# A change to a kernel

A Trainium2 kernel in raw Bass for eight cores. Each change is traced through the code before it is run; then its result is given, and at the end why.

## The inputs

From the reference program:

~~~python
kernel_name = 'mk_prb_d1_jaxref_2048_e792ce'
def setup_inputs(seed: int = 0):
    np.random.seed(seed)
    _w = jnp.asarray
    def _L0_attn_setup():
        import jax, jax.numpy as jnp
        import numpy as np
        BSZ, T, D, N, R = (2, 2048, 2048, 16, 128)
        key = jax.random.key(seed)
        ks = jax.random.split(key, 5)
        x = jax.random.normal(ks[0], (BSZ, T, D), dtype=jnp.float32)
        W_xproj = jax.random.normal(ks[1], (R + 2 * N, D), dtype=jnp.float32) * 0.02
        W_dt = jax.random.normal(ks[2], (D, R), dtype=jnp.float32) * 0.02
        b_dt = jnp.exp(jax.random.uniform(ks[3], (D,), minval=np.log(0.001), maxval=np.log(0.1)).astype(jnp.float32))
        A_log = jax.random.normal(ks[4], (D, N), dtype=jnp.float32) * 0.01
        D_param = jnp.ones((D,), dtype=jnp.float32)
        return {'x': x, 'W_xproj': W_xproj, 'W_dt': W_dt, 'b_dt': b_dt, 'A_log': A_log, 'D_param': D_param}
    _L0_attn_in = _L0_attn_setup()
    def _L0_ffn_setup():
        import jax, jax.numpy as jnp
        import numpy as np
        @jax.custom_vjp
        def ste_sign(x):
            return jnp.sign(x)
        def _ste_fwd(x):
            return (jnp.sign(x), None)
        def _ste_bwd(_, g):
            return (g,)
        ste_sign.defvjp(_ste_fwd, _ste_bwd)
        D_MODEL = 2048
        D_HIDDEN = 8192
        key = jax.random.key(seed)
        k_x, k_up, k_dn = jax.random.split(key, 3)
        x = jax.random.normal(k_x, (2, 2048, D_MODEL), dtype=jnp.float32)
        up_weight = jax.random.normal(k_up, (D_HIDDEN, D_MODEL), dtype=jnp.float32) * 0.02
        down_weight = jax.random.normal(k_dn, (D_MODEL, D_HIDDEN), dtype=jnp.float32) * 0.02
        up_scale = jnp.ones((D_HIDDEN,), dtype=jnp.float32)
        down_scale = jnp.ones((D_MODEL,), dtype=jnp.float32)
        output_scale = jnp.ones((1,), dtype=jnp.float32)
        return {'x': x, 'up_weight': up_weight, 'down_weight': down_weight, 'up_scale': up_scale, 'down_scale': down_scale, 'output_scale': output_scale}
    _L0_ffn_in = _L0_ffn_setup()
    _d = {
        "L0_attn_x": _L0_attn_in["x"],
        "L0_attn_W_xproj": _L0_attn_in["W_xproj"],
        "L0_attn_W_dt": _L0_attn_in["W_dt"],
        "L0_attn_b_dt": _L0_attn_in["b_dt"],
        "L0_attn_A_log": _L0_attn_in["A_log"],
        "L0_attn_D_param": _L0_attn_in["D_param"],
        "L0_ffn_up_weight": _L0_ffn_in["up_weight"],
        "L0_ffn_down_weight": _L0_ffn_in["down_weight"],
        "L0_ffn_up_scale": _L0_ffn_in["up_scale"],
        "L0_ffn_down_scale": _L0_ffn_in["down_scale"],
        "L0_ffn_output_scale": _L0_ffn_in["output_scale"],
    }
    _x0 = _d["L0_attn_x"]
    _d["L0_attn_x"] = jax.random.normal(jax.random.fold_in(jax.random.key(seed), 1), (16, 2048, 2048), dtype=_x0.dtype)
    del _x0
    return _d
~~~

## The kernel

This version passes the check below. Parts that the changes do not touch are left out, as marked.

~~~python
import numpy as np
import ml_dtypes
from contextlib import ExitStack
import concourse.bass as bass
import concourse.mybir as mybir
from concourse.bass_utils import run_bass_kernel_spmd
F32 = mybir.dt.float32
BF16 = mybir.dt.bfloat16
FP8 = mybir.dt.float8e4
AF = mybir.ActivationFunctionType
ALU = mybir.AluOpType
AX = mybir.AxisListType
B_CORE = 2
T = 2048
D = 2048
N = 16
HID = 8192
TT = 512
NT = (B_CORE * T) // TT
SEQ = T // TT
NDC = D // 128
NJ = HID // 128
UPT = NJ + 64
STEPS = NT * NDC
NPOS = STEPS * N
NU = NT * UPT
NPAIR = NPOS // 2
LB = 3
NWR = 4
NLD = 1
NYR = 11
GAP0 = 2.45
GAP = (NPOS + 12 - UPT * GAP0) / (NU - UPT)
H_LO = -44
H_HI = 2 * NPOS + 160
def unit_pos(m):
    return GAP0 * min(m, UPT) + GAP * max(m - UPT, 0)
def half(pos):
    return max(H_LO, int(np.floor(2 * pos + 1e-6)))
def by_half(positions):
    out = {}
    for i, pos in enumerate(positions):
        out.setdefault(half(pos), []).append(i)
    return out
def is_up(m):
    return m % UPT < NJ
def is_last_down(m):
    return m % UPT >= NJ and (m % UPT - NJ) % 4 == 3
def f_step(m):
    return (m // UPT) * NDC + (m % UPT - NJ) // 4
def bank_uses():
    out, n = [], -1
    for m in range(NU):
        if is_up(m) or (m % UPT - NJ) % 4 == 0:
            n += 1
        out.append(n)
    return out
def f_positions():
    out, pos = [], -100
    for m in range(NU):
        if is_last_down(m):
            pos = max(unit_pos(m) + 4.5, pos + 3)
            out.append(pos)
    return out
def ln_spots(k):
    return [256 * (k - 1) + 96 + 16 * a + b for a in range(8) for b in (7, 11)]
def plan_loads():
    jobs = []
    for k in range(1, NT):
        for i in range(8):
            jobs.append((256 * (k - 1) + 30 + 6 * i, "stat", k, i))
        for j in range(8):
            jobs.append((ln_spots(k)[2 * j] - 2, "norm", k, j))
    for m in range(UPT):
        for hf in range(2):
            jobs.append((unit_pos(m) - 1, "sign", m, hf))
    jobs.sort(key=lambda j: j[0])
    free = [-1000] * (NLD + 5) + [-1000] * 3 + [-190] * 4 + [unit_pos(NJ) + 1] * 4
    until = ([1e9] * NLD + [32 * q + 30 for q in range(5)]
             + [unit_pos(4 * q - 2) for q in (5, 6, 7)]
             + [unit_pos(4 * q - 2) for q in (12, 13, 14, 15)] + [unit_pos(UPT) - 8] * 4)
    turns = [0] * len(free)
    rows = []
    for pos, kind, a, b in jobs:
        e = min((e for e in range(len(free)) if pos < until[e]), key=lambda e: free[e])
        rows.append((kind, a, b, e, turns[e], free[e] + 1, pos))
        turns[e] += 1
        free[e] = pos
    return rows, turns
def carries(k):
    return k % SEQ != SEQ - 1
def carry_no(P):
    k = P // 128
    return 128 * (k - k // SEQ) + P % 128 + 1
def carried(s):
    k = s // NDC
    return NDC * (k - (k + SEQ - 1) // SEQ) + s % NDC + 1
def h0_no(s, n):
    k, c = divmod(s, NDC)
    t = (NDC + 1) * (k - (k + SEQ - 1) // SEQ)
    return t + (c + 2 if c else 1 + (n >= 8))
def s_before(s, n):
    for _ in range(n):
        s -= 1
        while s // NDC % SEQ == 0:
            s -= 1
    return s
def build_nc():
    nc = bass.Bass("TRN2", target_bir_lowering=False, dynamic_dma_scratch_size=2048)
    def dram(name, shape, dt, kind):
        return nc.dram_tensor(name, shape, dt, kind=kind).ap()
# ... lines 112 to 129 left out
    def sb(name, shape, dt):
        return stk.enter_context(nc.sbuf_tensor(name, shape, dt))
    def pst(name, shape, dt):
        return stk.enter_context(nc.psum_tensor(name, shape, dt))
    def sem(name):
        return stk.enter_context(nc.semaphore(name))
    with stk:
        xn = sb("xn", [128, NDC * TT], BF16)
        xs = sb("xs", [128, NDC * 128], BF16)
        bct = sb("bct", [128, 32 * TT], BF16)
        hid = sb("hid", [128, NJ * TT], BF16)
        w_t = sb("w_t", [128, 3 * 2 * TT], F32)
        acc = sb("acc", [128, 2 * 4 * TT], F32)
        Bu = sb("Bu", [128, LB * 2 * TT], F32)
        h0 = sb("h0", [128, 4 * N], F32)
        zero = sb("zero", [128, 2], F32)
        delta = sb("delta", [128, 2 * TT], F32)
        u_t = sb("u", [128, TT], F32)
        xc = sb("xc", [128, 2 * TT], BF16)
        ld = sb("ld", [128, NLD * 1024], F32)
        xnt = sb("xnt", [128, 2 * 512], BF16)
        dx = sb("dx", [128, TT], F32)
        yr = sb("yr", [128, NYR * TT], F32)
        xz = sb("xz", [128, 2 * TT], F32)
        wr = sb("wr", [128, NWR * 2048], FP8)
        wx_sb = sb("wx_sb", [128, NDC * 160], BF16)
        wdt_sb = sb("wdt_sb", [128, D], BF16)
        negA = sb("negA", [128, NDC * N], F32)
        st = sb("st", [128, NDC * N], F32)
        dr = sb("dr", [128, 2 * TT], BF16)
        bc = sb("bc", [32, 128], BF16)
        bdt_sb = sb("bdt_sb", [128, NDC], F32)
        dpar_sb = sb("dpar_sb", [128, NDC], F32)
        usc_sb = sb("usc_sb", [128, NJ], F32)
        dsos = sb("dsos", [128, NDC], F32)
        osc_sb = sb("osc_sb", [128, 1], F32)
        cv_sb = sb("cv_sb", [128, 3], F32)
        idf = sb("idf", [128, 128], F32)
        idb = sb("idb", [128, 128], BF16)
        ln = sb("ln", [128, 64], F32)
        ps_h = pst("ps_h", [128, 4 * 512], F32)
        ps_f = pst("ps_f", [128, 2 * 512], F32)
        ps_m = pst("ps_m", [128, 512], F32)
        ps_z = pst("ps_z", [128, 512], F32)
        ps_tr = ps_m[:, 0:256].bitcast(BF16)
        ps_trs = (ps_tr, ps_z[:, 0:256].bitcast(BF16))
        hidf = hid[:, :].bitcast(F32)
        xnf = xn[:, :].bitcast(F32)
        wx_f, wdt_f = hidf[:, 0:2560], hidf[:, 2560:4608]
        xn_v = xn[:, :].rearrange("p (s c t) -> p s c t", s=4, c=NDC)
        bc0 = yr[0:32, 0:256].bitcast(BF16)
        rows, turns = plan_loads()
        NPL = len(turns)
        place = ([ld[:, i * 1024:(i + 1) * 1024] for i in range(NLD)]
                 + [yr[:, 512 + q * 1024:512 + (q + 1) * 1024] for q in range(5)]
                 + [hidf[:, q * 1024:(q + 1) * 1024] for q in (5, 6, 7, 12, 13, 14, 15)]
                 + [xnf[:, q * 1024:(q + 1) * 1024] for q in range(4)])
        loads_at = by_half([r[5] for r in rows])
        uses_at = by_half([r[6] for r in rows])
        units_at = by_half([unit_pos(m) for m in range(NU)])
        evac_at = by_half([unit_pos(m) + 2.9 for m in range(NU)])
        turn = bank_uses()
        f_pos = f_positions()
        f_trans_at = by_half(f_pos)
        x_load_at = by_half([p - 4.5 for p in f_pos])
        o_add_at = by_half([p + 2.5 for p in f_pos])
        o_store_at = by_half([p + 4.5 for p in f_pos])
        w_store_at = by_half([unit_pos(m) + 0.6 for m in range(UPT)])
        w_load_at = by_half([unit_pos(m + UPT - NWR) + 2.1 for m in range(NU - UPT)])
        xn_load_at = by_half([max(unit_pos((k - 1) * UPT + NJ) + 1, 256 * (k - 1) + 224)
                              if k > 1 else unit_pos(UPT) - 7 for k in range(1, NT)])
        s_x0 = [sem(f"s_x0{i}") for i in range(4)]
        s_cst = sem("s_cst")
        s_ld = [sem(f"s_ld{i}") for i in range(NPL)]
        s_wl = [sem(f"s_wl{i}") for i in range(NWR)]
        s_ws = [sem(f"s_ws{i}") for i in range(NWR)]
        s_xss, s_bs, s_xn = sem("s_xss"), sem("s_bs"), sem("s_xn")
# ... lines 207 to 210 left out
        s_dadd = [sem(f"s_dadd{i}") for i in range(3)]
        s_xT, s_prj, s_dmm, s_mm = sem("s_xT"), sem("s_prj"), sem("s_dmm"), sem("s_mm")
        s_fT = sem("s_fT")
        s_junk, s_xnt, s_dr0 = sem("s_junk"), sem("s_xnt"), sem("s_dr0")
        s_negA, s_ds = sem("s_negA"), sem("s_ds")
# ... lines 216 to 218 left out
        s_dA, s_st, s_relu, s_f = sem("s_dA"), sem("s_st"), sem("s_relu"), sem("s_f")
# ... lines 220 to 226 left out
        s_half, s_quarter, s_y = sem("s_half"), sem("s_quarter"), sem("s_y")
        s_dA0, s_zero, s_h0, s_hs0 = sem("s_dA0"), sem("s_zero"), sem("s_h0"), sem("s_hs0")
        def x0(ts):
            return hidf[:, 8192 + ts * 2048:8192 + (ts + 1) * 2048]
        def wslot(m):
            return wr[:, (m % NWR) * 2048:(m % NWR + 1) * 2048]
        def dslot(s):
            return delta[:, (s % 2) * TT:(s % 2 + 1) * TT]
        def xslot(s):
            return xc[:, (s % 2) * TT:(s % 2 + 1) * TT]
        def yslot(s):
            return yr[:, (s % NYR) * TT:(s % NYR + 1) * TT]
        def zslot(s):
            return xz[:, (s % 2) * TT:(s % 2 + 1) * TT]
        def pair(P):
            row = ps_h[:, (P % 2) * 1024:(P % 2 + 1) * 1024]
            return row, row.rearrange("p (n t) -> p n t", n=2)
        def bslot(P):
            row = Bu[:, (P % LB) * 2 * TT:(P % LB + 1) * 2 * TT]
            return row, row.rearrange("p (n t) -> p n t", n=2)
        def aslot(s):
            return acc[:, (s % 2) * 2048:(s % 2 + 1) * 2048]
        def rows_of(t, s):
            k, c = divmod(s, NDC)
            return t[k * TT:(k + 1) * TT, c * 128:(c + 1) * 128].rearrange(
                "(b p) c -> p b c", p=128)
        def blocks(t):
            return t.rearrange("p (b c) -> p b c", b=4)
        def added(s, n):
            if s < NDC:
                return s_padd, 4 * s + (n - 5) // 2 + 1
            if n == 15:
                return s_padd, 4 * NDC + s - NDC + 1
            i = n // 2 % 3
            if i == 1:
                return s_dadd[1], 16 * (s - NDC + 1)
            return s_dadd[i], 16 * (2 * (s - NDC) + (2 if n >= 11 else 1))
        def freed(s, n):
            return (s_acc0, s + 1) if s < NDC and n >= 12 else added(s, n)
        def used(row):
            kind, a, i = row[:3]
            if kind == "stat":
                return s_junk, 8 + 16 * (a - 1) + 2 * i + 2
            if kind == "norm":
                return s_xnt, 16 * a + 2 * i + 2
            return s_sg, 2 * a + i + 1
        def last_used(e):
            return used([r for r in rows if r[3] == e][-1])
        before = {(r[3], r[4] + 1): used(r) for r in rows}
# ... lines 276 to 281 left out
        def tensor_program():
            pe = nc.tensor
            pe.wait_ge(s_cst, 176)
            for i in range(16):
                ts, g = divmod(i, 4)
                pe.wait_ge(s_xnt, i + 1)
                if i >= 2:
                    pe.wait_ge(s_ev0, i - 1)
                for b in range(4):
                    o = (i % 2) * 512 + b * 128
                    ins = pe.transpose(ps_trs[i % 2][:, b * 128:(b + 1) * 128],
                                       xnt[:, o:o + 128], idb[:, :])
                ins.then_inc(s_xT, 1)
                if g == 3:
                    pe.wait_ge(s_ev0, i + 1)
                    if ts == 0:
                        pe.wait_ge(s_wcast, 1)
                    for lo, hi, o in ((128, 160, 512), (0, 128, 0)):
                        for c in range(NDC):
# ... lines 301 to 305 left out
                        if ts == 3:
                            ins.then_inc(s_prj, 1)
            m_free = z_free = (s_ev0, 16)
            for h in range(H_LO, H_HI):
                s, o = divmod(h + 28, 32)
                if o == 0 and 0 <= s < STEPS:
                    k, c = divmod(s, NDC)
                    if s == 0:
                        pe.wait_ge(s_dr0, 1)
                        pe.wait_ge(s_wcast, 2)
                    elif c == 0:
                        pe.wait_ge(s_drbc, 8 * k)
                    pe.wait_ge(*m_free)
                    pe.matmul(ps_m[:, :], wdt_sb[:, c * 128:(c + 1) * 128],
                              dr[:, (k % 2) * TT:(k % 2 + 1) * TT],
                              start=True, stop=True).then_inc(s_dmm, 1)
                    m_free = (s_sp, s + 1)
                k, o = h // 512 + 1, h % 512 - 192
                if 1 <= k < NT and 0 <= o < 256 and o % 32 in (14, 22):
                    i = o // 32 * 2 + (o % 32 == 22)
                    pe.wait_ge(s_xnt, 16 * k + i + 1)
                    pe.wait_ge(*m_free)
                    for b in range(4):
                        e = (i % 2) * 512 + b * 128
                        ins = pe.transpose(ps_tr[:, b * 128:(b + 1) * 128],
                                           xnt[:, e:e + 128], idb[:, :])
                    ins.then_inc(s_xT, 1)
                    m_free = (s_xs, 16 * (k - 1) + i + 1)
                if 1 <= k < NT and 0 <= o < 256 and o % 64 == 58:
                    ts = o // 64
                    pe.wait_ge(s_xs, 16 * (k - 1) + 4 * ts + 4)
                    pe.wait_ge(*m_free)
                    for lo, hi, at in ((0, 128, 0), (128, 160, 128)):
                        for c in range(NDC):
                            ins = pe.matmul(ps_m[0:hi - lo, at:at + 128],
                                            wx_sb[:, c * 160 + lo:c * 160 + hi],
                                            xs[:, c * 128:(c + 1) * 128],
                                            start=(c == 0), stop=(c == NDC - 1))
                    ins.then_inc(s_prj, 1)
                    m_free = (s_drbc, 8 * (k - 1) + 2 * ts + 2)
                for m in units_at.get(h, ()):
                    k, j = divmod(m, UPT)
                    if k == 0:
                        pe.wait_ge(s_sg, 2 * m + 2)
                    else:
                        pe.wait_ge(s_wl[m % NWR], 16 * ((m - UPT) // NWR + 1))
                    q = (j - NJ) % 4
                    if j < NJ or q == 0:
                        if turn[m] == 0:
                            pe.wait_ge(s_dr0, 1)
                        elif turn[m] == 1:
                            pe.wait_ge(s_bc0, 1)
                        else:
                            pe.wait_ge(*evac[turn[m] - 2])
                    if j == 0 and k:
                        pe.wait_ge(s_xn, 64 * k)
                    if NJ <= j < NJ + 4:
                        pe.wait_ge(s_relu, NJ * k + 16 * q + 16)
                    b = turn[m] % 2
                    for i in range(16):
                        o = (16 * q + i) * TT
                        rhs = xn_v[:, :, i] if j < NJ else hid[:, o:o + TT]
                        ins = pe.matmul(ps_f[:, b * 512:(b + 1) * 512],
                                        wslot(m)[:, i * 128:(i + 1) * 128], rhs,
                                        start=(i == 0 and (j < NJ or q == 0)),
                                        stop=(i == 15 and (j < NJ or q == 3)))
                    ins.then_inc(s_mm, 1)
                for s in f_trans_at.get(h, ()):
                    pe.wait_ge(s_f, s + 1)
                    pe.wait_ge(*z_free)
                    for b in range(4):
                        ins = pe.matmul(ps_z[:, b * 128:(b + 1) * 128],
                                        yslot(s)[:, b * 128:(b + 1) * 128], idf[:, :],
                                        start=True, stop=True, is_transpose=True)
                    ins.then_inc(s_fT, 1)
                    z_free = (s_oadd, s + 1)
        def scalar_program():
            act = nc.scalar
            for to, of in ((idb, idb_d), (cv_sb, cv_d)):
                act.dma_start(to[:, :], of[:, :]).then_inc(s_cst, 16)
            act.dma_start(wx_f, wx_d[:, :]).then_inc(s_cst, 16)
            act.dma_start(wdt_f, wdt_d[:, :]).then_inc(s_cst, 16)
            for to, of in ((negA, alog_d), (bdt_sb, bdt_d), (dpar_sb, dpar_d), (usc_sb, usc_d),
                           (dsos, dsc_d), (osc_sb, osc_d), (idf, idf_d)):
                act.dma_start(to[:, :], of[:, :]).then_inc(s_cst, 16)
            act.add_instruction(mybir.InstLoadActFuncSet(
                name=nc.get_next_instruction_name(), act_func_set_id=6, ins=[], outs=[]))
            act.wait_ge(s_zero, 1)
            def mean_square(k):
                act.wait_ge(s_lnsum, k + 1)
                act.mul(ln[:, 24:28], ln[:, 20:24], -1.0 / D).then_inc(s_lnm, 1)
                act.mul(ln[:, 28:32], ln[:, 16:20], 1.0 / D).then_inc(s_lnm, 1)
                act.wait_ge(s_lnm, 2 * k + 2)
                act.activation(ln[:, 32:36], ln[:, 24:28], AF.Square).then_inc(s_lnm2, 1)
            def rstd(k):
                act.wait_ge(s_lnvar, k + 1)
                act.activation(ln[:, 40:44], ln[:, 36:40], AF.Ln,
                               bias=cv_sb[:, 0:1]).then_inc(s_lnl, 1)
                act.wait_ge(s_lnl, k + 1)
                act.activation(ln[:, 44:48], ln[:, 40:44], AF.Exp,
                               scale=cv_sb[:, 1:2]).then_inc(s_lnrstd, 1)
            for ts in range(4):
                for hf in range(2):
# ... lines 409 to 420 left out
            for i in range(16):
# ... lines 422 to 428 left out
                if i == 1:
                    act.activation(negA[:, :], negA[:, :], AF.Exp).then_inc(s_negA, 1)
                    act.wait_ge(s_negA, 1)
                    act.mul(negA[:, :], negA[:, :], cv_sb[:, 2:3]).then_inc(s_negA, 1)
                    act.mul(dsos[:, :], dsos[:, :], osc_sb[:, 0:1]).then_inc(s_ds, 1)
                    act.wait_ge(s_negA, 2)
                    act.wait_ge(s_ds, 1)
            act.wait_ge(s_prj, 2)
            act.copy(dr[:, 0:TT], ps_f[:, 0:512]).then_inc(s_dr0, 1)
            for h in range(H_LO, H_HI):
                s, o = divmod(h + 21, 32)
                if o == 0 and 0 <= s < STEPS:
# ... lines 441 to 448 left out
                    if s // NDC % SEQ:
# ... lines 450 to 452 left out
                        act.activation(h0[:, (s % 2) * N:(s % 2 + 1) * N],
                                       negA[:, c * N:(c + 1) * N], AF.Exp,
                                       scale=dslot(s)[:, 0:1]).then_inc(s_dA0, 1)
                k, o = h // 512 + 1, h % 512 - 192
                if 1 <= k < NT and o == -32:
# ... lines 458 to 478 left out
                for r in uses_at.get(h, ()):
# ... lines 480 to 482 left out
                    if kind == "stat":
# ... lines 484 to 489 left out
                        act.activation(xnt[:, 0:1024], buf, AF.Copy,
                                       accum_out=ln[:, 8 + c:9 + c]).then_inc(s_junk, 1)
                    elif kind == "norm":
                        ts = i // 2
                        if i == 0:
                            act.wait_ge(s_lnnmr, a + 1)
                            act.wait_ge(s_junk, 8 + 16 * a)
                        for e in range(2):
                            if i:
                                act.wait_ge(s_xT, 16 * a + 2 * i + e - 1)
                            act.activation(xnt[:, e * 512:(e + 1) * 512],
                                           buf[:, e * 512:(e + 1) * 512], AF.Identity,
                                           scale=ln[:, 44 + ts:45 + ts],
                                           bias=ln[:, 48 + ts:49 + ts]).then_inc(s_xnt, 1)
                    else:
                        if i == 0 and a >= NWR:
                            act.wait_ge(s_mm, a - NWR + 1)
                            act.wait_ge(s_ws[a % NWR], 16 * (a // NWR))
                        act.activation(wslot(a)[:, i * 1024:(i + 1) * 1024], buf, AF.Sign,
                                       saturate=False).then_inc(s_sg, 1)
                s, o = divmod(h - 24, 32)
                if o == 0 and 0 <= s < STEPS:
                    act.wait_ge(s_xc[s % 2], 16 * (s // 2 + 1))
                    if s:
                        act.wait_ge(s_y, s)
                    act.activation(dx[:, :], xslot(s), AF.Identity,
                                   scale=dpar_sb[:, s % NDC:s % NDC + 1]).then_inc(s_dx, 1)
                P, o = divmod(h - 3, 4)
                if o == 0 and 0 <= P < NPOS // 2:
                    if carries(P // 128):
                        col = 2 * P % 256
                        act.wait_ge(s_w, P + 1)
                        act.copy(st[:, col:col + 2], pair(P)[1][:, :, TT - 1]).then_inc(s_st, 1)
                P, o = divmod(h + 5, 4)
                if o == 0 and 0 <= P < NPOS // 2:
                    s, n = divmod(2 * P, N)
                    if n == 0:
                        act.wait_ge(s_delta, s + 1)
# ... lines 528 to 533 left out
                    if s // NDC % SEQ:
# ... lines 535 to 537 left out
                        act.copy(bslot(P)[1][:, :, 0],
                                 h0[:, (2 + s % 2) * N + n:(2 + s % 2) * N + n + 2])
                    else:
                        act.copy(states[:, :, 0], zero[:, :])
                    act.activation(row[:, 1:512], dslot(s)[:, 1:512], AF.Exp,
                                   scale=negA[:, col:col + 1])
                    act.activation(row[:, 513:1024], dslot(s)[:, 1:512], AF.Exp,
                                   scale=negA[:, col + 1:col + 2]).then_inc(s_dA, 1)
                for m in evac_at.get(h, ()):
                    j = m % UPT
                    b = turn[m] % 2
                    if is_up(m):
                        act.wait_ge(s_mm, m + 1)
                        if m == 0:
                            act.wait_ge(s_wcast, 2)
                            act.wait_ge(s_sum0, 8)
                            act.wait_ge(s_xnt, 16)
                        if m in (20, 24, 28):
                            act.wait_ge(*last_used(NLD + m // 4))
                        if m in (48, 52, 56, 60):
                            act.wait_ge(*last_used(NLD + m // 4 - 4))
                        act.activation(hid[:, j * TT:(j + 1) * TT],
                                       ps_f[:, b * 512:(b + 1) * 512], AF.Relu,
                                       scale=usc_sb[:, j:j + 1]).then_inc(s_relu, 1)
        def vector_program():
            dve = nc.vector
            for ts in range(4):
                for hf in range(2):
                    c = ts * 2 + hf
                    if hf == 0:
                        dve.wait_ge(s_x0[ts], 16)
                    dve.reduce_sum(ln[:, 8 + c:9 + c], x0(ts)[:, hf * 1024:(hf + 1) * 1024],
                                   axis=AX.X).then_inc(s_sum0, 1)
            for i in range(16):
                ts, g = divmod(i, 4)
                dve.wait_ge(s_xT, i + 1)
                dve.tensor_copy(xn[:, ts * 2048 + g * 512:ts * 2048 + (g + 1) * 512],
                                ps_trs[i % 2][:, 0:512]).then_inc(s_ev0, 1)
            dve.wait_ge(s_prj, 1)
            dve.tensor_copy(bc0, ps_f[0:32, 512:1024]).then_inc(s_bc0, 1)
            for h in range(H_LO, H_HI):
                P, o = divmod(h, 4)
                if o == 0 and 0 <= P < NPAIR:
                    s, n = divmod(2 * P + 1, N)
                    k, c = divmod(s, NDC)
                    row = pair(P)[0]
                    dve.wait_ge(s_dA, P + 1)
                    dve.wait_ge(s_Bu, P + 1)
                    dve.tensor_tensor_scan(row, row, bslot(P)[0], 0.0,
                                           ALU.mult, ALU.add).then_inc(s_scan, 1)
                    if n % 2:
                        i = n // 2 % 3
                        if n < 4:
                            to = aslot(s)[:, (n - 1) * TT:(n + 1) * TT]
                            if n == 1 and s >= 2:
                                dve.wait_ge(s_quarter, s - 1)
                        else:
                            to = w_t[:, i * 2 * TT:(i + 1) * 2 * TT]
                            if n >= 11:
                                dve.wait_ge(*freed(s, n - 6))
                            elif s:
                                dve.wait_ge(*freed(s - 1, n + 6))
                        if c == 0 and n in (1, 3, 9):
                            if k == 0:
                                dve.wait_ge(s_bct[{1: 1, 3: 3, 9: 5}[n]], 16)
                            elif n != 3:
                                dve.wait_ge(s_bct[{1: 1, 9: 3}[n]], 16 * (k + 1))
                        dve.wait_ge(s_scan, P + 1)
                        dve.tensor_tensor(to, row,
                                          bct[:, (15 + n) * TT:(17 + n) * TT],
                                          ALU.mult).then_inc(s_w, 1)
                s, o = divmod(h - 31, 32)
                if o == 0 and 0 <= s < NDC:
                    dve.wait_ge(s_w, 8 * s + 8)
                    dve.wait_ge(*added(s, 11))
                    dve.tensor_tensor(aslot(s), aslot(s), w_t[:, 0:4 * TT],
                                      ALU.add).then_inc(s_acc0, 1)
                for m in evac_at.get(h, ()):
                    if is_last_down(m):
                        s = f_step(m)
                        c, b = s % NDC, turn[m] % 2
                        dve.wait_ge(s_mm, m + 1)
                        dve.wait_ge(s_y, s + 1)
                        if s == 0:
                            dve.wait_ge(s_ds, 1)
                        dve.scalar_tensor_tensor(yslot(s), ps_f[:, b * 512:(b + 1) * 512],
                                                 dsos[:, c:c + 1], yslot(s),
                                                 ALU.mult, ALU.add).then_inc(s_f, 1)
                for s in o_add_at.get(h, ()):
                    dve.wait_ge(s_fT, s + 1)
                    dve.wait_ge(s_xz[s % 2], 16 * (s // 2 + 1))
                    dve.tensor_tensor(zslot(s), zslot(s), ps_z[:, :],
                                      ALU.add).then_inc(s_oadd, 1)
        def gpsimd_program():
            pool = nc.gpsimd
            def sums(k):
                pool.wait_ge(s_junk, 8 + 16 * k)
                if k == 0:
                    pool.wait_ge(s_sum0, 8)
                a = ln[:, 0:16].rearrange("p (c h) -> p c h", h=2)
                pool.tensor_tensor(ln[:, 16:24], a[:, :, 0], a[:, :, 1],
                                   ALU.add).then_inc(s_lnsum, 1)
            def variance(k):
                pool.wait_ge(s_lnm2, k + 1)
                pool.tensor_tensor(ln[:, 36:40], ln[:, 28:32], ln[:, 32:36],
                                   ALU.subtract).then_inc(s_lnvar, 1)
            def shift(k):
                pool.wait_ge(s_lnrstd, k + 1)
                pool.tensor_tensor(ln[:, 48:52], ln[:, 24:28], ln[:, 44:48],
                                   ALU.mult).then_inc(s_lnnmr, 1)
            pool.memset(zero[:, :], 0.0).then_inc(s_zero, 1)
            sums(0)
# ... lines 650 to 654 left out
            for h in range(H_LO, H_HI):
# ... lines 656 to 663 left out
                if o == 0 and 0 <= s < STEPS:
# ... lines 665 to 668 left out
                    pool.tensor_tensor(u_t[:, :], dslot(s), xslot(s),
                                       ALU.mult).then_inc(s_u, 1)
                P, o = divmod(h + 8, 4)
                if o == 0 and 0 <= P < NPAIR:
# ... lines 673 to 681 left out
                    if k % SEQ and (n == 0 or n == 8 and c == 0):
# ... lines 683 to 692 left out
                        pool.tensor_tensor(u0B, bct[:, :].rearrange(
                            "p (n t) -> p n t", n=2 * N)[:, lo:hi, 0],
                            u_t[:, 0:1].to_broadcast([128, hi - lo]),
                            ALU.mult).then_inc(s_hs0, 1)
                        pool.tensor_tensor(dAst, dAst, st[:, c * N + lo:c * N + hi],
                                           ALU.mult).then_inc(s_hs0, 1)
                        pool.wait_ge(s_hs0, 2 * t)
                        pool.tensor_tensor(u0B, u0B, dAst, ALU.add).then_inc(s_h0, 1)
                    if P >= LB:
                        pool.wait_ge(s_scan, P - LB + 1)
                    x = 1 if k % SEQ else 0
                    pool.tensor_tensor(bslot(P)[1][:, :, x:TT],
                                       u_t[:, :].unsqueeze(1).to_broadcast(
                                           [128, 2, TT])[:, :, x:TT],
                                       bct[:, n * TT:(n + 2) * TT].rearrange(
                                           "p (n t) -> p n t", n=2)[:, :, x:TT],
                                       ALU.mult).then_inc(s_Bu, 1)
                g, o = divmod(h - 1, 2)
                if o == 0 and 0 <= g < NPOS and 4 < g % N < (12 if g < 256 else N) and g % 2:
# ... lines 712 to 719 left out
                    if n < 15 and s >= NDC:
                        pool.dma_start(to, of, accum_op=ALU.add).then_inc(s_dadd[i], 16)
                    else:
                        pool.tensor_tensor(to, to, of, ALU.add).then_inc(s_padd, 1)
                s, o = divmod(h - 41, 32)
                if o == 0 and 0 <= s < STEPS:
                    a = aslot(s)
                    if s < NDC:
                        pool.wait_ge(s_acc0, s + 1)
                    else:
                        pool.wait_ge(*added(s, 13))
                        pool.wait_ge(*added(s, 15))
                    pool.tensor_tensor(a[:, 0:2 * TT], a[:, 0:2 * TT], a[:, 2 * TT:4 * TT],
                                       ALU.add).then_inc(s_half, 1)
                s, o = divmod(h - 45, 32)
                if o == 0 and 0 <= s < STEPS:
                    a = aslot(s)
                    pool.wait_ge(s_half, s + 1)
                    if s == 0:
                        pool.wait_ge(s_bs, 16)
                    if s < NYR and s % 2:
                        pool.wait_ge(*last_used(NLD + s // 2))
                    if s >= NYR:
                        pool.wait_ge(s_fT, s - NYR + 1)
                    pool.tensor_tensor(yslot(s), a[:, 0:TT], a[:, TT:2 * TT],
                                       ALU.add).then_inc(s_quarter, 1)
                s, o = divmod(h - 49, 32)
                if o == 0 and 0 <= s < STEPS:
                    pool.wait_ge(s_quarter, s + 1)
                    pool.wait_ge(s_dx, s + 1)
                    pool.tensor_tensor(yslot(s), yslot(s), dx[:, :],
                                       ALU.add).then_inc(s_y, 1)
        def sync_program():
            sp = nc.sync
            for ts in range(4):
                sp.dma_start(x0(ts), x_d[ts * 128:(ts + 1) * 128, :]).then_inc(s_x0[ts], 16)
            def load_row(r):
                kind, a, i, e, t = rows[r][:5]
                if t:
                    sp.wait_ge(*before[e, t])
                elif e >= NLD + 12:
                    sp.wait_ge(s_mm, NJ)
                elif e >= NLD + 8:
                    sp.wait_ge(s_xnt, 16)
                    sp.wait_ge(s_sum0, 8)
                if kind == "sign":
                    of = w_d[a, :, i * 1024:(i + 1) * 1024]
                else:
                    row = a * TT + (i // 2) * 128
                    of = x_d[row:row + 128, (i % 2) * 1024:(i % 2 + 1) * 1024]
                sp.dma_start(place[e], of).then_inc(s_ld[e], 16)
            for r in loads_at[H_LO]:
                if rows[r][5] < -200:
                    load_row(r)
            for ts in range(4):
                sp.wait_ge(s_ev0, 4 * ts + 4)
                sp.dma_start(scr_x[0, ts], xn[:, ts * 2048:(ts + 1) * 2048]).then_inc(s_xss, 16)
            sp.wait_ge(s_bc0, 1)
            sp.dma_start(scr_bc[0].rearrange("(r t) -> r t", r=32), bc0).then_inc(s_bs, 16)
            def load_bct(k, lo, hi, i):
                sp.dma_start(bct[:, lo * TT:hi * TT],
                             scr_bc[k, lo * TT:hi * TT].partition_broadcast(128)
                             ).then_inc(s_bct[i], 16)
            for h in range(H_LO, H_HI):
                for r in loads_at.get(h, ()):
                    if rows[r][5] >= -200:
                        load_row(r)
                s, o = divmod(h + 33, 32)
                if o == 0 and 0 <= s < STEPS:
                    k, c = divmod(s, NDC)
                    if c == 0:
                        sp.wait_ge(s_xss, 64 * (k + 1))
                    if s >= 2:
                        sp.wait_ge(s_dx, s - 1)
                        sp.wait_ge(s_u, s - 1)
                    sp.dma_start(blocks(xslot(s)),
                                 scr_x[k, :, :, c * 128:(c + 1) * 128].rearrange(
                                     "b p t -> p b t")).then_inc(s_xc[s % 2], 16)
                if h == -30:
                    sp.wait_ge(s_bs, 16)
                    for i, (lo, hi) in enumerate(((0, 2), (16, 18), (2, 8), (18, 24), (8, 16),
                                                  (24, 32))):
                        load_bct(0, lo, hi, i)
# ... lines 803 to 814 left out
                if 1 <= k < NT and o == -1:
                    sp.wait_ge(s_w, 128 * k)
                    load_bct(k, 24, 32, 3)
                for m in w_store_at.get(h, ()):
                    sp.wait_ge(s_sg, 2 * m + 2)
                    sp.dma_start(scr_w[m], wslot(m)).then_inc(s_ws[m % NWR], 16)
# ... lines 821 to 823 left out
                    sp.wait_ge(s_xs, 16 * (k - 1) + 4 * ts + 4)
                    sp.dma_start(scr_x[k, ts], xs[:, :]).then_inc(s_xss, 16)
                if 1 <= k < NT and 0 <= o < 256 and o % 64 == 62:
                    ts = o // 64
                    sp.wait_ge(s_drbc, 8 * (k - 1) + 2 * ts + 2)
                    sp.dma_start(scr_bc[k].rearrange("(r t) -> r t", r=32)[
                        :, ts * 128:(ts + 1) * 128], bc[:, :]).then_inc(s_bs, 16)
                for i in xn_load_at.get(h, ()):
                    k = i + 1
                    sp.wait_ge(s_mm, (k - 1) * UPT + NJ)
                    sp.wait_ge(s_xss, 64 * (k + 1))
                    if k == 1:
                        for e in range(NLD + 12, NLD + 16):
                            if turns[e]:
                                sp.wait_ge(*last_used(e))
                    for ts in range(4):
                        sp.dma_start(xn[:, ts * 2048:(ts + 1) * 2048],
                                     scr_x[k, ts]).then_inc(s_xn, 16)
                for i in w_load_at.get(h, ()):
                    m = i + UPT
                    sp.wait_ge(s_mm, m - NWR + 1)
                    if i < NWR:
                        sp.wait_ge(s_ws[m % NWR], 16 * (UPT // NWR))
                    sp.dma_start(wslot(m), scr_w[m % UPT]).then_inc(s_wl[m % NWR], 16)
                for s in x_load_at.get(h, ()):
                    if s >= 2:
                        sp.wait_ge(s_os[s % 2], 16 * (s // 2))
                    sp.dma_start(blocks(zslot(s)), rows_of(x_d, s)).then_inc(s_xz[s % 2], 16)
                for s in o_store_at.get(h, ()):
                    sp.wait_ge(s_oadd, s + 1)
                    sp.dma_start(rows_of(out_d, s), blocks(zslot(s))).then_inc(s_os[s % 2], 16)
            for i in range(2):
                sp.wait_ge(s_os[i], 16 * (STEPS // 2))
            n_dadd = STEPS - NDC
            sp.wait_ge(s_dadd[0], 32 * n_dadd)
# ... lines 859 to 912 left out
~~~

## The check

Each version is built for the chip and then run in the instruction-level simulator with its race detector on. The run must end, and the outputs must be finite and agree with the reference within bounds. A version can fail by a data race, a semaphore race, a deadlock, NaN or inf, wrong values, a read of memory that it has not written, or a refusal by the build. The simulator fills memory that was never written with NaN and refuses most reads of bytes that still belong to an earlier tile.

## Change 1, to the kernel above

~~~diff
--- before.py
+++ after.py
@@ -28,7 +28,7 @@
 LB = 3
 NWR = 4
 NLD = 1
-NYR = 11
+NYR = 10
 GAP0 = 2.45
 GAP = (NPOS + 12 - UPT * GAP0) / (NU - UPT)
 H_LO = -44
@@ -75,8 +75,8 @@
         for hf in range(2):
             jobs.append((unit_pos(m) - 1, "sign", m, hf))
     jobs.sort(key=lambda j: j[0])
-    free = [-1000] * (NLD + 5) + [-1000] * 3 + [-190] * 4 + [unit_pos(NJ) + 1] * 4
-    until = ([1e9] * NLD + [32 * q + 30 for q in range(5)]
+    free = [-1000] * (NLD + 4) + [-1000] * 3 + [-190] * 4 + [unit_pos(NJ) + 1] * 4
+    until = ([1e9] * NLD + [32 * q + 30 for q in range(4)]
              + [unit_pos(4 * q - 2) for q in (5, 6, 7)]
              + [unit_pos(4 * q - 2) for q in (12, 13, 14, 15)] + [unit_pos(UPT) - 8] * 4)
     turns = [0] * len(free)
@@ -151,6 +151,7 @@
         dx = sb("dx", [128, TT], F32)
         yr = sb("yr", [128, NYR * TT], F32)
         xz = sb("xz", [128, 2 * TT], F32)
+        f_t = sb("f", [128, TT], F32)
         wr = sb("wr", [128, NWR * 2048], FP8)
         wx_sb = sb("wx_sb", [128, NDC * 160], BF16)
         wdt_sb = sb("wdt_sb", [128, D], BF16)
@@ -181,7 +182,7 @@
         rows, turns = plan_loads()
         NPL = len(turns)
         place = ([ld[:, i * 1024:(i + 1) * 1024] for i in range(NLD)]
-                 + [yr[:, 512 + q * 1024:512 + (q + 1) * 1024] for q in range(5)]
+                 + [yr[:, 512 + q * 1024:512 + (q + 1) * 1024] for q in range(4)]
                  + [hidf[:, q * 1024:(q + 1) * 1024] for q in (5, 6, 7, 12, 13, 14, 15)]
                  + [xnf[:, q * 1024:(q + 1) * 1024] for q in range(4)])
         loads_at = by_half([r[5] for r in rows])
@@ -373,10 +374,13 @@
                 for s in f_trans_at.get(h, ()):
                     pe.wait_ge(s_f, s + 1)
                     pe.wait_ge(*z_free)
-                    for b in range(4):
-                        ins = pe.matmul(ps_z[:, b * 128:(b + 1) * 128],
-                                        yslot(s)[:, b * 128:(b + 1) * 128], idf[:, :],
-                                        start=True, stop=True, is_transpose=True)
+                    pe.wait_ge(s_y, s + 1)
+                    for i, a in enumerate((f_t, yslot(s))):
+                        for b in range(4):
+                            ins = pe.matmul(ps_z[:, b * 128:(b + 1) * 128],
+                                            a[:, b * 128:(b + 1) * 128], idf[:, :],
+                                            start=(i == 0 and b == 0), stop=(i == 1),
+                                            is_transpose=True, skip_group_check=True)
                     ins.then_inc(s_fT, 1)
                     z_free = (s_oadd, s + 1)
         def scalar_program():
@@ -553,12 +557,20 @@
                             act.wait_ge(s_sum0, 8)
                             act.wait_ge(s_xnt, 16)
                         if m in (20, 24, 28):
-                            act.wait_ge(*last_used(NLD + m // 4))
+                            act.wait_ge(*last_used(NLD + m // 4 - 1))
                         if m in (48, 52, 56, 60):
-                            act.wait_ge(*last_used(NLD + m // 4 - 4))
+                            act.wait_ge(*last_used(NLD + m // 4 - 5))
                         act.activation(hid[:, j * TT:(j + 1) * TT],
                                        ps_f[:, b * 512:(b + 1) * 512], AF.Relu,
                                        scale=usc_sb[:, j:j + 1]).then_inc(s_relu, 1)
+                    elif is_last_down(m):
+                        s = f_step(m)
+                        c = s % NDC
+                        act.wait_ge(s_mm, m + 1)
+                        if s:
+                            act.wait_ge(s_fT, s)
+                        act.activation(f_t[:, :], ps_f[:, b * 512:(b + 1) * 512], AF.Identity,
+                                       scale=dsos[:, c:c + 1]).then_inc(s_f, 1)
         def vector_program():
             dve = nc.vector
             for ts in range(4):
@@ -612,17 +624,6 @@
                     dve.wait_ge(*added(s, 11))
                     dve.tensor_tensor(aslot(s), aslot(s), w_t[:, 0:4 * TT],
                                       ALU.add).then_inc(s_acc0, 1)
-                for m in evac_at.get(h, ()):
-                    if is_last_down(m):
-                        s = f_step(m)
-                        c, b = s % NDC, turn[m] % 2
-                        dve.wait_ge(s_mm, m + 1)
-                        dve.wait_ge(s_y, s + 1)
-                        if s == 0:
-                            dve.wait_ge(s_ds, 1)
-                        dve.scalar_tensor_tensor(yslot(s), ps_f[:, b * 512:(b + 1) * 512],
-                                                 dsos[:, c:c + 1], yslot(s),
-                                                 ALU.mult, ALU.add).then_inc(s_f, 1)
                 for s in o_add_at.get(h, ()):
                     dve.wait_ge(s_fT, s + 1)
                     dve.wait_ge(s_xz[s % 2], 16 * (s // 2 + 1))
@@ -737,7 +738,7 @@
                     pool.wait_ge(s_half, s + 1)
                     if s == 0:
                         pool.wait_ge(s_bs, 16)
-                    if s < NYR and s % 2:
+                    if s < 9 and s % 2:
                         pool.wait_ge(*last_used(NLD + s // 2))
                     if s >= NYR:
                         pool.wait_ge(s_fT, s - NYR + 1)
@@ -757,9 +758,9 @@
                 kind, a, i, e, t = rows[r][:5]
                 if t:
                     sp.wait_ge(*before[e, t])
-                elif e >= NLD + 12:
+                elif e >= NLD + 11:
                     sp.wait_ge(s_mm, NJ)
-                elif e >= NLD + 8:
+                elif e >= NLD + 7:
                     sp.wait_ge(s_xnt, 16)
                     sp.wait_ge(s_sum0, 8)
                 if kind == "sign":
@@ -833,7 +834,7 @@
                     sp.wait_ge(s_mm, (k - 1) * UPT + NJ)
                     sp.wait_ge(s_xss, 64 * (k + 1))
                     if k == 1:
-                        for e in range(NLD + 12, NLD + 16):
+                        for e in range(NLD + 11, NLD + 15):
                             if turns[e]:
                                 sp.wait_ge(*last_used(e))
                     for ts in range(4):
~~~

### Trace

1. The diff, in order.
 - `NYR` 11 → 10: `yr` is [128, 5120] F32, and `yslot(s)` is taken mod 10.
 - `plan_loads`: one fewer `yr` landing place in `free` and `until` (5 → 4).
 - New `f_t` [128, 512] F32.
 - `place`: four `yr` places instead of five.
 - PE f-transposes: add wait `s_y`; eight matmuls into `ps_z` instead of four.
 - ACT: `last_used` indices lowered by one; new last-down evacuation of `ps_f` into `f_t`, incrementing `s_f`.
 - DVE: evacuation block removed, with its waits on `s_mm`, `s_y`, `s_ds`.
 - Pool: `s < NYR and s % 2` becomes `s < 9 and s % 2`.
 - SP: place thresholds 12/8 become 11/7; the `xn` place range becomes 11..14.

2. Space. `yr` loses 512*4 = 2048 bytes per partition and `f_t` adds 2048. The sum is unchanged.

3. Landing places. The list is now 1 `ld`, 4 `yr`, 7 `hidf`, 4 `xnf`: 16 in all, indices 0, 1–4, 5–11, 12–15. `free` has 5+3+4+4 = 16 and `until` has 1+4+3+4+4 = 16. `hidf` 12..15 are indices 8..11, and `NLD + 7` = 8 agrees. `xnf` starts at 12 = `NLD + 11`, and `range(12, 16)` covers it. ACT at m=20 uses `NLD + 4` = 5, the first `hidf` place; m=48 uses `NLD + 7` = 8. The renumbering is consistent.

4. `yr` places against y slots. Place q covers columns 512+1024q to 1536+1024q, slots 2q+1 and 2q+2, so q=0..3 covers slots 1..8. Pool waits at s = 1, 3, 5, 7 for q = 0..3, before either slot of the pair is written. Slot 9 receives no load; slot 0 holds `bc0`, guarded by `s_bs`. These accesses are ordered.

5. ACT evacuation. `b = turn[m] % 2` is set above the `if`, so `b` is defined in the `elif`. `dsos` is scaled by ACT, which already ran `act.wait_ge(s_ds, 1)`. `f_t` is overwritten for s only after `s_fT >= s`, when the transposes of s-1 have completed; PE reads it after `s_f >= s+1`. The PSUM source has F32 dtype, a legal ScalarE read. The definition of `evac` is left out; the printed code still increments `s_f` once per last-down unit, in the same order.

6. PE accumulation. Does clearing only at i=0, b=0 spoil the sum? The Trainium skill's PSUM page states that a `first_mm` matmul clears the whole 2 KiB bank's bits on the quadrants it writes, and that a matmul without it overwrites where the bit is clear and adds where set. Blocks 1–3 of `f_t` therefore overwrite, and the four blocks of `yslot(s)` add. The never-accumulates remark concerns 1- and 2-byte transposes; that page says an fp32 transpose did set the bit. `ps_z` reuse is gated by `z_free`. No wrong value is shown here.

7. Removed DVE waits. `s_mm` moved to ACT and `s_y` to PE; `s_ds` is covered on ACT. DVE's later `o_add` still waits `s_fT`, which now follows both.

8. `NYR` in the Pool wait: `if s >= NYR: pool.wait_ge(s_fT, s - NYR + 1)`. Pool now waits for the transposes of step s-10 instead of s-11. Does PE reach those without help from instructions behind that Pool wait? The constants: NT = 8, STEPS = 128, NPOS = 2048, NU = 1024, UPT = 128, GAP = (2060 - 313.6)/896 = 1.9491. The Pool wait sits at h = 32s + 45.

9. First trips. s=10: h = 365, needs `s_fT >= 1`. Step 0's last down is m=67 at 164.15; its f position is 168.65, h = 337. That precedes 365. Step s=25: h = 845, needs step 15, m=127 at 311.15, f position 315.65, h = 631. Steps 11 to 24 lie between, with f spacing 9.8 positions against 16 for Pool. They close.

10. Block crossing, s=26: Pool's h = 32*26 + 45 = 877, and it needs `s_fT >= 17`, the transposes of step 16. `f_step(195)` = 16 + (67 - 64)//4 = 16, so m=195. `unit_pos(195)` = 313.6 + 67*1.9491 = 444.19. ACT's evacuation is at 447.09, h = 894; PE's transposes are at 448.69, h = 897. Both lie later than h = 877 in the planned order. With `NYR = 11`, s=26 needed only 16, and s=27 (h = 909) needed 17, after 897. That is why 11 was enough.

11. Does lateness become a cycle? Pool is held at h = 877 and issues in program order. `P, o = divmod(h + 8, 4)` gives Pool's Bu for P=222 at h = 880, behind the wait. Bu for P=221 was at h = 876 and is issued.

12. DVE: scan P=222 is at h = 888, with `dve.wait_ge(s_Bu, P + 1)`, that is 223. Each P increments `s_Bu` once, so it stays at 222. The multiply incrementing `s_w` for P=222 follows that scan, so `s_w` stays at 222.

13. ACT: `divmod(h - 3, 4)` gives P=222 at h = 891. `carries(222 // 128)` = `carries(1)`: 1 % 4 is not 3, so the branch runs `act.wait_ge(s_w, P + 1)`, 223. ACT stops at h = 891 and never reaches h = 894, where m=195 is evacuated and `s_f` becomes 17.

14. PE: at h = 897 it runs `pe.wait_ge(s_f, s + 1)` with 17, never met, so `s_fT` stays at 16. Pool waits for PE, PE for ACT, ACT for DVE, DVE for Pool. The cycle is closed entirely by printed waits. In the version before, DVE did the evacuation, and Pool's wait for `s_fT` 17 came at h = 909.

15. Could any left-out Pool line break it? They are further instructions in the same in-order stream and cannot bring P=222's Bu ahead of h = 877. The `tensor_tensor` incrementing `s_Bu` is printed once per P.

16. Weighing. Renumbering, `f_t` handoff and accumulation in `ps_z` hold on the printed lines. The shortened y ring makes a four-engine cycle at step 26 that occurs on every schedule, since it depends only on program order and counts. The expected result is that the run stops with Pool, DVE, ACT and PE all blocked: a deadlock.

Verdict before the run: it deadlocks (chance of passing: 3 in 100).

### Result

The version deadlocked.

~~~text
DeadlockException: Deadlock detected!
simulate(): machine quiescent with 5 timeline(s) still parked — deadlock:
  Core 0: PL waits for PE, PE waits for ACT, ACT waits for PL.
  Core 0: PL is stuck at I-45321 (EventSemaphore, just before kernel.py:745): s_fT (Sem151) is 16 and must be >= 17. PE I-20354 (Matmult, kernel.py:380) would add 1, but comes 79 instructions after I-20275, where PE is stuck; 111 more instructions would add to it.
  Core 0: PE is stuck at I-20275 (EventSemaphore, just before kernel.py:341): s_xs (Sem169) is 27 and must be >= 28. ACT I-7346 (TensorCopy, kernel.py:472) would add 1, but comes 3 instructions after I-7343, where ACT is stuck; 84 more instructions would add to it.
  Core 0: ACT is stuck at I-7343 (EventSemaphore, just before kernel.py:519): s_y (Sem187) is 26 and must be >= 27. PL I-45329 (TensorTensor, kernel.py:751) would add 1, but comes 8 instructions after I-45321, where PL is stuck; 101 more instructions would add to it.
  Core 0: DVE is stuck at I-39011 (EventSemaphore, just before kernel.py:598): s_Bu (Sem183) is 222 and must be >= 223. PL I-45326 (TensorTensor, kernel.py:705) would add 1, but comes 5 instructions after I-45321, where PL is stuck; 801 more instructions would add to it.
  Core 0: SP is stuck at I-1228 (EventSemaphore, just before kernel.py:826): s_xs (Sem169) is 27 and must be >= 28. ACT I-7346 (TensorCopy, kernel.py:472) would add 1, but comes 3 instructions after I-7343, where ACT is stuck; 84 more instructions would add to it.
~~~

## Trying a fix

Step 10 found it: Pool's `s_fT` is 16 and needs 17 at h = 877, before PE's h = 897. ACT stops earlier than step 13 says, at `s_y` 27, h = 888; PE therefore stops at `s_xs` 28. A smaller `GAP0` advances step 16 without spending space.

~~~diff
--- before.py
+++ after.py
@@ -30,5 +30,5 @@
 NLD = 1
 NYR = 10
-GAP0 = 2.45
+GAP0 = 2.33
 GAP = (NPOS + 12 - UPT * GAP0) / (NU - UPT)
 H_LO = -44
~~~

`GAP` becomes 1.966. Transposes of steps 16, 32 and 48 move to about h = 869, 1372 and 1875, before Pool's 877, 1389 and 1901; later blocks have more room. Each `y` still precedes its transpose, and the last positions barely move. Space is unchanged. The risks are the replanned loads around positions 135 to 151, where one place serves alone, and unproved summation of fp32 transposes in `ps_z`. The orders counted favour a pass. Chance of passing: 80 in 100.

The patched version passed the check.

The run confirms that retiming through `GAP0` ends the deadlock, and its outputs agree with the reference; the patched version was not run on a chip. It cures the fault: the release of step 16 now stands before Pool's wait. The same line also moves steps 17 and 32, planned at h = 912 and 1396 against waits at 909 and 1389, ahead of those waits. A later planned position alone is not a cycle, and no run shows that these two would have deadlocked. No wait is added and no part of the change is given up; the first block's units stand closer together, later ones wider.

## Why change 1 failed

The rule that decides the case, from code and message, is that each engine stops in order at an unmet wait. A ring's reuse wait is therefore safe only when everything that leads to its release stands ahead of what that wait holds back.

In the passing kernel, `NYR = 11` put the wait for 17 at h = 909, after the transposes that supply it.

A chip would likely hang too: the Trainium skill names unsatisfiable semaphore waits as a hang cause (not run).

The trace in hindsight. The forecast of a deadlock was right, and step 10 decided it. Steps 11 and 12 hold as well; the message confirms step 12's 222 for `s_Bu`.

Step 13 is false in "ACT stops at h = 891", as the try says. Step 14 is false in "PE: at h = 897 it runs": PE stops at h = 890, at its projection wait. Its "ACT for DVE" is false too: ACT waits directly for Pool. Its "DVE for Pool" is true, but that wait is not part of the cycle. Step 16's "four-engine cycle" is three engines; DVE is a bystander.

The failing run left the accumulation in step 6 open. The patched version keeps those matmuls and passed with its outputs compared, so the check bears them out.

To carry over. When a ring shared between engines loses a slot, recompute for each step the issue position of the reuse wait against the release, and check every in-order wait ahead of that release for a dependence on the waiting engine.
